# A change to a kernel

A Trainium2 kernel in raw Bass. Each change is traced through the code before it is run; then its result is given, and at the end why.

## The inputs

The reference program's inputs, by name, type and shape:

~~~text
x: float32 [1250, 512]
src: int32 [40000]
dst: int32 [40000]
edge_weight: float32 [40000]
L0_gnn_W_self: float32 [512, 512]
L0_gnn_W_neigh: float32 [512, 512]
L0_gnn_bias: float32 [512]
L0_gnn_gamma: float32 [512]
L0_gnn_beta: float32 [512]
L0_mix_Wq: float32 [512, 512]
L0_mix_bq: float32 [512]
L0_mix_Wk: float32 [512, 512]
L0_mix_bk: float32 [512]
L0_mix_Wv: float32 [512, 512]
L0_mix_bv: float32 [512]
L0_mix_Wo: float32 [512, 512]
L0_mix_bo: float32 [512]
L0_mix_W1: float32 [512, 256]
L0_mix_b1: float32 [256]
L0_mix_W2: float32 [256, 512]
L0_mix_b2: float32 [512]
L0_mix_g1: float32 [512]
L0_mix_be1: float32 [512]
L0_mix_g2: float32 [512]
L0_mix_be2: float32 [512]
L0_ffn_Wg: float32 [512, 16]
L0_ffn_bg: float32 [16]
L0_ffn_We: float32 [16, 512, 512]
L0_ffn_be: float32 [16, 512]
L1_gnn_W_conv: float32 [512, 128]
L1_gnn_b_conv: float32 [128]
L1_gnn_W_lin: float32 [128, 512]
L1_gnn_b_lin: float32 [512]
L1_mix_Wq: float32 [512, 512]
L1_mix_bq: float32 [512]
L1_mix_Wk: float32 [512, 512]
L1_mix_bk: float32 [512]
L1_mix_Wv: float32 [512, 512]
L1_mix_bv: float32 [512]
L1_mix_Wo: float32 [512, 512]
L1_mix_bo: float32 [512]
L1_mix_temperature: float32 [1]
L1_ffn_ln_g: float32 [512]
L1_ffn_ln_b: float32 [512]
L1_ffn_w_r: float32 [8, 512]
L1_ffn_b_r: float32 [8]
L1_ffn_W1: float32 [8, 512, 2048]
L1_ffn_b1: float32 [8, 2048]
L1_ffn_W2: float32 [8, 2048, 512]
L1_ffn_b2: float32 [8, 512]
~~~

## The kernel

This version passes the check below. Parts that the changes do not touch are left out, as marked.

~~~python
# ... lines 1 to 3 stand in the diff
from concourse import mybir
ALU = mybir.AluOpType
ACT = mybir.ActivationFunctionType
F32 = mybir.dt.float32
F32R = mybir.dt.float32r
I32 = mybir.dt.int32
U32 = mybir.dt.uint32
BF16 = mybir.dt.bfloat16
AX_X = mybir.AxisListType.X
P = 128
D = 512
KD = D // P
NODES = 1250
NT = 125
T = NODES // NT
HEADS, DH = 8, 64
LN_EPS = 1e-5
FLOW_EPS = 1e-6
EDGES = 40000
BANK = 12
# ... lines 24 to 33 stand in the diff
REST = EDGES - FULL * P
DST = NB * BUCKET
# ... lines 36 to 44 stand in the diff
CELL = QUARTER * BANK
UNITS = [(0, 0, 1), (0, 1, BANKS)] + [(n, 0, min(BANKS, BLOCKS - n * BANKS)) for n in range(1, -(-BLOCKS // BANKS))]
MADE = 17
# ... lines 48 to 52 left out
SLOT_TILES = (2 * NODES + EXPERTS * (P - 1)) // P
class Steps:
    def __init__(self, engine, semaphore):
        self.engine, self.semaphore = engine, semaphore
        self.before, self.done, self.round, self.per_round = 0, 0, None, 0
    def count(self):
        if self.round is None:
            return self.before + self.done
        return self.round * self.per_round + (self.before + self.done)
    def step(self, instruction):
        instruction.then_inc(self.semaphore, 1)
        self.done += 1
    def settle(self):
        self.engine.wait_ge(self.semaphore, self.count())
    def link(self, instruction):
        self.step(instruction)
        self.settle()
    @contextmanager
    def rounds(self, n, per_round):
        self.before, self.done = self.before + self.done, 0
        with self.engine.Fori(0, n) as j:
            self.round, self.per_round = j, per_round
            yield j
            assert self.done == per_round, (self.done, per_round)
        self.before, self.done, self.round = self.before + n * per_round, 0, None
def staggered(steps, per_round, first, second, third, n=T, ways=2):
    first(0, 0)
    first(1, 1)
    second(0, 0)
    first(2, 2 % ways)
    second(1, 1)
    third(0, 0)
    rounds = (n - 3) // ways
    with steps.rounds(rounds, per_round) as j:
        for i in range(2, 2 + ways):
            t = j * ways + i
            first(t + 1, (i + 1) % ways)
            second(t, i % ways)
            third(t - 1, (i - 1) % ways)
    for t in range(2 + ways * rounds, n):
        if t + 1 < n:
            first(t + 1, (t + 1) % ways)
        second(t, t % ways)
        third(t - 1, (t - 1) % ways)
    third(n - 1, (n - 1) % ways)
# ... lines 98 to 103 left out
def nothing(t, u):
# ... lines 105 to 107 left out
def tile(a, t):
    return a[0:NT, t, :] if isinstance(t, int) else a[0:NT, bass.ds(t, 1), :].squeeze(1)
def column(a, t):
    return a[0:NT, t:t + 1] if isinstance(t, int) else a[0:NT, bass.ds(t, 1)]
ROW_CUTS = (slice(0, 112), slice(112, NT))
def tile_rows(cut, t):
    return slice(t * NT + cut.start, t * NT + cut.stop)
# ... lines 115 to 118 left out
class Memory:
    def __init__(self, nc, stack, prefix=""):
        self.nc, self.stack, self.prefix, self.numbers = nc, stack, prefix, []
        if prefix:
            stack.callback(self.clear)
    def sb(self, name, shape, dtype=F32):
        return self.stack.enter_context(self.nc.sbuf_tensor(self.prefix + name, shape, dtype))
    def psum(self, name, shape, dtype=F32):
        return self.stack.enter_context(self.nc.psum_tensor(self.prefix + name, shape, dtype))
    def sem(self, name):
        semaphore = self.stack.enter_context(self.nc.semaphore(self.prefix + name))
        self.numbers.append(semaphore.num)
        return semaphore
    def clear(self):
        first = self.numbers[0]
        for i, number in enumerate(self.numbers):
            if i + 1 == len(self.numbers) or self.numbers[i + 1] != number + 1:
                self.nc.gpsimd.sem_clear(range(first, number + 1))
                first = self.numbers[min(i + 1, len(self.numbers) - 1)]
class Norm:
    def __init__(self, m, name):
# ... lines 140 to 142 left out
        self.var_ready = m.sem(name + "_var_ready")
        self.std_ready = m.sem(name + "_std_ready")
# ... lines 145 to 152 left out
    def variance(self, nc, steps, t=None):
# ... lines 154 to 165 left out
        steps.engine.wait_ge(self.std_ready, 1 if t is None else t + 1)
# ... lines 167 to 178 left out
class Cut:
    def __init__(self, arena):
        self.arena, self.used = arena, 0
    def take(self, *shape):
        size = math.prod(shape)
        part = self.arena[:, self.used:self.used + size]
# ... lines 185 to 190 left out
class Positions:
    def __init__(self, nc, m, qkv, work, work2, turned, mixed_w, banks):
        cut = Cut(qkv[:].rearrange("p a t d -> p (a t d)"))
        self.hot = cut.take(NB * EP // 2).bitcast(BF16).rearrange("p (k n) -> p k n", k=BLOCKS)
        self.chosen = cut.take(BANKS, NB * BANK)
        self.same, self.from_own, self.from_bucket = (cut.take(CELL)[0:CELL] for _ in range(3))
        self.resume, self.upto, self.minus, self.prefix, self.over = (
            cut.take(QUARTERS, BLOCKS)[0:CELL] for _ in range(5))
        self.prefix_i = cut.take(QUARTERS, BLOCKS)[0:CELL].bitcast(I32)
        self.base_h = cut.take(QUARTERS * BLOCKS)[0:CELL].bitcast(BF16).rearrange("p (h q k) -> p h q k", h=2, q=QUARTERS)
# ... lines 201 to 203 left out
        self.groups, self.own_groups, self.groups_upto, self.last = (cut.take(QUARTERS)[0:CELL] for _ in range(4))
        self.groups_i = cut.take(QUARTERS)[0:CELL].bitcast(I32)
# ... lines 206 to 212 left out
        self.weight, self.low, self.block, self.src_f, self.rank = pieces[4:9]
# ... lines 214 to 217 left out
        self.before, self.ones = m.sb("before_h", [P, P], BF16), m.sb("ones_h", [P, P], BF16)
# ... lines 219 to 221 left out
        self.ps = banks.rearrange("p (u j) n -> p u j n", u=2)
        self.ps_count, self.ps_prefix = (banks[0:CELL, bank, 0:QUARTERS * BLOCKS].rearrange("p (q k) -> p q k", q=QUARTERS)
                                         for bank in (4, 6))
        self.ps_total, self.ps_first = banks[0:CELL, 5, 0:QUARTERS], banks[0:CELL, 7, 0:QUARTERS]
# ... lines 226 to 228 left out
        self.s = {n: m.sem("po_" + n) for n in names.split()}
    def load(self, sp, A, g):
        s = self.s
        for to, name, arrived in ((self.dst_i, "dst", s["dst_loaded"]), (self.src_i, "src", s["loaded"]),
                                  (self.weight, "edge_weight", s["loaded"])):
            sp.dma_start(to[:, 0:FULL], A[name][0:FULL * P].rearrange("(p e) -> p e", e=FULL)).then_inc(arrived, 16)
            if name == "dst":
                sp.wait_ge(s["padded"], 3)
            sp.dma_start(to[0:REST, FULL:FULL + 1], A[name][FULL * P:EDGES].rearrange("(p e) -> p e", e=1)).then_inc(arrived, 16)
        sp.wait_ge(s["made"], 1)
        sp.dma_start(g.sorted_edges.rearrange("(p s) f -> p s f", p=P), self.fill).then_inc(s["filled"], 16)
        for cut in ROW_CUTS:
            sp.dma_start(g.x[cut], A["x"].rearrange("(t p) d -> p t d", p=NT)[cut]).then_inc(g.x_loaded, 16)
    def constants(self, nc, pool, g):
        s = self.s
        nc.gpsimd.memset(self.fill, -1.0).then_inc(s["made"], 1)
        nc.gpsimd.memset(self.ones[:], 1.0).then_inc(s["made"], 1)
        nc.gpsimd.memset(g.ones[:], 1.0).then_inc(s["made"], 1)
        nc.gpsimd.memset(g.ident[:], 0.0).then_inc(s["made"], 1)
# ... lines 248 to 253 left out
        same, from_own = (a.rearrange("p (b e) -> p b e", b=QUARTER) for a in (self.same, self.from_own))
# ... lines 255 to 268 left out
        nc.gpsimd.tensor_copy(self.ident_h, g.ident[:]).then_inc(s["made"], 1)
# ... lines 270 to 277 left out
    def scatter(self, nc, pool, g):
        s = self.s
        pool.wait_ge(s["filled"], 16)
        for i, (n, first, last) in enumerate(UNITS):
            pool.wait_ge(s["slots_made"], i + 1)
            for e in range(n * SECTION + first * BANK, min(n * SECTION + last * BANK, FULL + 1)):
                rows = P if e < FULL else REST
                nc.gpsimd.indirect_dma_start(
                    g.sorted_edges, bass.IndirectOffsetOnAxis(ap=self.edge_slot[0:rows, e:e + 1], axis=0),
                    self.records[0:rows, e, :], None).then_inc(g.scattered, 16)
        pool.wait_ge(g.scattered, 16 * (FULL + 1))
    def mark(self, nc, dve, c):
# ... lines 290 to 292 left out
        v.memset(self.weight[:, FULL:EP], 0.0).then_inc(s["padded"], 1)
# ... lines 294 to 301 left out
    def record_weights(self, nc, dve, c):
        s, v, r = self.s, nc.vector, slice(0, P)
        dve.wait_ge(s["loaded"], 64)
# ... lines 305 to 311 left out
    def record_places(self, nc, dve, c):
# ... lines 313 to 316 left out
        c.step(v.scalar_tensor_tensor(records[r, :, 0], self.block[r], -float(NT), self.src_f[r], ALU.mult, ALU.add))
        c.link(v.scalar_tensor_tensor(records[r, :, 1], self.block[r], float(BUCKET), self.low[r], ALU.mult, ALU.add))
    def bases(self, nc, dve, c, g):
# ... lines 320 to 323 left out
        flat = [a.rearrange("p q k -> p (q k)") for a in (self.upto, self.resume, self.ps_count, self.minus)]
        v.tensor_tensor_scan(flat[0], flat[1], flat[2], 0.0, ALU.mult, ALU.add).then_inc(s["cumulated"], 1)
        v.tensor_scalar(flat[3], flat[2], -1.0, None, ALU.mult).then_inc(s["negated"], 1)
# ... lines 327 to 333 stand in the diff
        v.tensor_tensor_scan(self.groups_upto, g.ones[0:CELL, 0:QUARTERS], self.own_groups, 0.0, ALU.mult,
                             ALU.add).then_inc(s["grouped"], 1)
        dve.wait_ge(s["prefixed"], 1)
        c.link(v.tensor_copy(self.prefix_i, self.ps_prefix))
        c.link(v.tensor_scalar(self.prefix_i, self.prefix_i, 255, None, ALU.bitwise_and))
        c.link(v.tensor_copy(self.base_h[:, 1], self.prefix_i))
        c.link(v.tensor_tensor(self.over, self.ps_prefix, self.base_h[:, 1], ALU.subtract))
        dve.wait_ge(s["offset"], 1)
        first = self.ps_first.unsqueeze(2).broadcast_to([CELL, QUARTERS, BLOCKS])
        v.scalar_tensor_tensor(self.base_h[:, 0], first, float(GROUP), self.over, ALU.mult, ALU.add).then_inc(s["base_made"], 1)
        c.link(v.tensor_tensor(self.last, self.ps_first, self.groups, ALU.add))
    def count_groups(self, nc, dve, g):
        v, s = nc.vector, self.s
        for q in range(QUARTERS):
            v.tensor_scalar(self.past[:, q, :], g.iota[0:CELL, 0:NG], self.last[:, q:q + 1], None,
                            ALU.is_ge).then_inc(s["past_made"], 1)
    def take_table(self, nc, dve, c, g):
        v, s = nc.vector, self.s
        dve.wait_ge(s["tabled"], 1)
        c.link(v.tensor_scalar(self.table, self.ps_table, float(NB - 1), float(BUCKET), ALU.min, ALU.mult))
        c.link(v.tensor_copy(g.group_offset[0:1, :], self.table))
    def ranks(self, nc, dve, c, units):
        s, v, r = self.s, nc.vector, slice(0, P)
        for i in units:
            n, first, last = UNITS[i]
# ... lines 359 to 375 left out
    def count(self, pe, g):
# ... lines 377 to 386 left out
        pe.matmul(self.ps_total, self.same, self.upto[:, :, BLOCKS - 1], start=True, stop=True).then_inc(s["totalled"], 1)
        prefix = self.ps_prefix.rearrange("p q k -> p (q k)")
# ... lines 389 to 393 left out
        pe.matmul(self.ps_first, self.from_bucket, self.own_groups, start=True, stop=False)
        pe.matmul(self.ps_first, g.ones[0:CELL, 0:CELL], self.groups_upto, start=False, stop=True).then_inc(s["offset"], 1)
        pe.wait_ge(s["base_made"], 1)
        pe.wait_ge(s["past_made"], QUARTERS)
        for i, (n, first, last) in enumerate(UNITS):
# ... lines 399 to 414 left out
class Shared:
    def __init__(self, nc, stack):
        m = Memory(nc, stack)
        self.x, self.xn = None, m.sb("xn_rows", [P, T, D])
        self.ones, self.ident = m.sb("ones", [P, P]), m.sb("ident", [P, P])
        self.before, self.iota = m.sb("before", [P, P]), m.sb("iota", [P, ONE_HOT])
# ... lines 421 to 423 left out
        self.group_offset = m.sb("group_offset", [1, NG], I32)
        self.x_loaded = m.sem("x_loaded")
# ... lines 426 to 432 stand in the diff
        self.slot_out = nc.dram_tensor("slot_out", ((SLOT_TILES + 1) * P, D), F32).ap()
def load_matrix(sp, buffer, matrix, arrived):
    sp.dma_start(buffer[:], matrix.rearrange("(k p) n -> p k n", p=P)).then_inc(arrived, 16)
def load_row(sp, buffer, vector, arrived):
    sp.dma_start(buffer[:], vector.partition_broadcast(P)).then_inc(arrived, 16)
def flow_attention(nc, A, g, arena):
    with ExitStack() as stack:
        m = Memory(nc, stack, "fa_")
        beta = m.sb("beta", [P, D])
        cut = Cut(arena)
# ... lines 443 to 448 left out
        w = {n: m.sb(n, [P, KD, D]) for n in ("Wq", "Wk", "Wv")}
        w["Wo"] = wo
        rows = {n: m.sb(n, [P, D]) for n in ("bq", "bk", "bv", "be1")}
        rows["b2"] = b2
        after = Cut(arena[:, 2 * T * DST + T * D:])
# ... lines 454 to 456 left out
        turned = m.sb("turned", [P, 2, KD, NT])
# ... lines 458 to 464 left out
        ps_a, ps_b, ps_c, ps_k, ps_q = (banks[:, i, :] for i in range(2, 7))
# ... lines 466 to 473 left out
        s = {n: m.sem(n) for n in names.split()}
        block = stack.enter_context(nc.Block(no_gpsimd_drain=True))
        side_out = w["Wv"]
        late_turned, late_bank = k[:, 0:2, 0:KD * NT], banks[:, 7, 0:KD * NT]
        late_outputs = (ps_k, ps_q)
        def out(ps, t_rows=NT):
            return ps[0:NT, :]
        @block.sync
        def _(sp):
            positions.load(sp, A, g)
            for n in ("Wq", "Wk", "Wv"):
                load_matrix(sp, w[n], A["L0_mix_" + n], s["weights"])
            for n in ("g1", "be1", "bq", "bk", "bv", "g2", "be2", "bo", "b2"):
                load_row(sp, rows[n], A["L0_mix_" + n], s["weights"])
            load_row(sp, beta, A["L0_gnn_beta"], s["weights"])
            load_matrix(sp, w["Wo"], A["L0_mix_Wo"], s["weights"])
            load_matrix(sp, w1, A["L0_mix_W1"], s["weights"])
            load_matrix(sp, w2, A["L0_mix_W2"], s["weights"])
            sp.dma_start(b1[:], A["L0_mix_b1"].rearrange("(k p) -> p k", p=P), allow_slow_non_contiguous=True).then_inc(s["weights"], 16)
            sp.wait_ge(s["weights"], 16 * 17)
# ... lines 494 to 500 stand in the diff
            sp.dma_start(g.slot_rows.rearrange("(n p) d -> p n d", p=P),
                         positions.zeros[:].unsqueeze(1).broadcast_to([P, g.slot_tiles, D])).then_inc(positions.s["zeroed"], 16)
# ... lines 503 to 514 stand in the diff
            positions.constants(nc, pool, g)
# ... lines 516 to 522 stand in the diff
            nc.gpsimd.memset(b2, 0.0).then_inc(s["cleared"], 1)
            pool.wait_ge(s["cleared"], 1 + T + 1)
        @block.vector
        def _(dve):
            v = nc.vector
            c = Steps(dve, s["chain"])
# ... lines 529 to 535 left out
            dve.wait_ge(g.x_loaded, 16 * len(ROW_CUTS))
# ... lines 537 to 547 left out
            def prepare(t, u):
# ... lines 549 to 551 left out
                v.tensor_tensor(work[r, u, :], work[r, u, :], rows["be1"][r, :], ALU.add).then_inc(s["in_ready"], 1)
            def add_bias(name, ps, to, t):
                dve.wait_ge(s[name + "_done"], t + (3 if name == "v" else 1))
                v.tensor_tensor(tile(to, t), out(ps), rows["b" + name][r, :], ALU.add).then_inc(s[name + "_out"], 1)
# ... lines 556 to 635 left out
            def attended(t, u):
                dve.wait_ge(s["d_done"], t + 3)
                c.link(v.tensor_tensor(work2[r, u, :], out((ps_b, ps_c)[u]), rows["bo"][r, :], ALU.add))
                v.tensor_tensor(tile(v_, t), work2[r, u, :], tile(g.xn, t), ALU.add).then_inc(s["d_out"], 1)
# ... lines 640 to 649 left out
            def prepare_ff(t, u):
# ... lines 651 to 653 left out
                v.tensor_tensor(work[r, u, :], work[r, u, :], rows["be2"][r, :], ALU.add).then_inc(s["f_in"], 1)
            def add_up(t, u):
                c.link(v.tensor_tensor(work2[r, u, :], tile(v_, t), rows["b2"][r, :], ALU.add))
                dve.wait_ge(s["f_done"], t + 3)
                v.tensor_tensor(work2[r, u, :], work2[r, u, :], ps_c[r, :], ALU.add).then_inc(s["f_out"], 1)
# ... lines 659 to 673 left out
        def _(act):
            n1.root(nc, act)
            for t in range(T):
                act.wait_ge(s["lifted"], 1)
                nc.scalar.activation(tile(g.xn, t), tile(g.x, t), ACT.Identity, bias=column(lift, t),
                                     scale=column(n1.rstd, t)).then_inc(s["normed"], 1)
            n2.root(nc, act)
            def copy_turned(done, ready, used, t, u):
                act.wait_ge(done, t + 3)
                act.wait_ge(used, t + 1)
                nc.scalar.copy(turned[:, u].rearrange("p k n -> p (k n)"), ps_t[:, u, 0:KD * NT]).then_inc(ready, 1)
            def evacuate(t, u):
                copy_turned(s["turned_out"], s["turned_ready"], s["v_done"], t, u)
            def sigmoids(t, u):
                for name, to in (("q", q), ("k", k)):
                    act.wait_ge(s[name + "_out"], t + 2)
                    nc.scalar.activation(tile(to, t), tile(to, t), ACT.Sigmoid).then_inc(s[name + "_ready"], 1)
            a = Steps(act, s["allocated"])
            staggered(a, 0, evacuate, sigmoids, nothing)
            def side(t):
                u = t % 2
                act.wait_ge(s["side_turned"], t + 1)
# ... lines 696 to 705 stand in the diff
            nc.scalar.activation(to_sink[0:NT], to_sink[0:NT], ACT.Sigmoid).then_inc(s["exponent"], 1)
            nc.scalar.activation(share[0:NT], to_source[0:NT], ACT.Exp).then_inc(s["exponent"], 1)
            for i in range(KD):
                act.wait_ge(s["mix_done"], i + 1)
                nc.scalar.copy(mixed_w[:, i, :], (ps_b, ps_c)[i % 2]).then_inc(s["mix_out"], 1)
            def clear(part):
                n = part.shape[1] // D
                nc.scalar.copy(part.rearrange("p (n d) -> p n d", n=n),
                               positions.zeros[:].unsqueeze(1).broadcast_to([P, n, D])).then_inc(s["act_cleared"], 1)
# ... lines 715 to 727 stand in the diff
            behind_mix += [wo.rearrange("p k d -> p (k d)")[:, i * 2 * D:(i + 1) * 2 * D] for i in range(2)]
            behind_mix += [kv_t.rearrange("p k n -> p (k n)"), k_sum, q_sum]
            behind_attend = [arena[:, at:at + 2 * D] for at in range(0, T * D, 2 * D)]
            behind_attend += [mixed_w.rearrange("p k d -> p (k d)")[:, i * 2 * D:(i + 1) * 2 * D] for i in range(2)]
            copy_d(0)
            for t in range(T):
                if t + 1 < T:
                    copy_d(t + 1)
                for part in SIDE_IN_ATTEND.get(t, ()):
# ... lines 737 to 744 left out
            def gelu(t, u):
                act.wait_ge(s["h_done"], t + 3)
                act.wait_ge(s["f_done"], t + 1)
                nc.scalar.activation(hidden[:, u, 0, :], ps_a[:, 0:NT], ACT.Gelu, bias=b1[:, 0:1]).then_inc(s["h_ready"], 1)
                nc.scalar.activation(hidden[:, u, 1, :], ps_b[:, 0:NT], ACT.Gelu, bias=b1[:, 1:2]).then_inc(s["h_ready"], 1)
# ... lines 750 to 765 left out
        def _(pe):
            for n in ("turned_out", "v_done", "scaled_used", "w_used", "d_turned", "d_done", "f_turned", "h_done", "f_done"):
                pe.sem_inc(s[n], 2)
            pe.sem_inc(s["q_out"], 1)
            pe.sem_inc(s["k_out"], 1)
            pe.sem_inc(s["v_out"], 1)
            pe.sem_inc(s["d_out"], 1)
            pe.sem_inc(s["f_out"], 1)
            pe.sem_inc(s["h_ready"], 2)
# ... lines 775 to 777 left out
            ones = g.ones[0:NT, :]
            def turn(ready, done, source):
# ... lines 780 to 790 left out
            def project(t, u):
                pe.wait_ge(s["turned_ready"], t + 1)
                for name, ps in (("q", ps_a), ("k", ps_b), ("v", ps_c)):
                    pe.wait_ge(s[name + "_out"], t + 1)
                    linear(ps, u, w["W" + name]).then_inc(s[name + "_done"], 1)
# ... lines 796 to 802 left out
            pe.matmul(ps_q, ones, q_sum[0:NT, :], start=True, stop=True)
            pe.wait_ge(s["k_summed"], T - 1)
            pe.matmul(ps_k, ones, k_sum[0:NT, :], start=True, stop=True).then_inc(s["sums_done"], 1)
# ... lines 806 to 812 stand in the diff
                    last = pe.transpose(ps_t[:, u, i * NT:(i + 1) * NT], g.xn[0:NT, t, i * P:(i + 1) * P],
# ... lines 814 to 828 stand in the diff
                pe.wait_ge(s["scaled_ready"], t * 2 + 2)
                pe.matmul(ps_q, ones, work[0:NT, u, :], start=is_tile(t, 0), stop=is_tile(t, T - 1))
                pe.matmul(ps_k, ones, work2[0:NT, u, :], start=is_tile(t, 0),
                          stop=is_tile(t, T - 1)).then_inc(s["scaled_used"], 1)
                if is_tile(t, T - 1):
                    pe.wait_ge(s["scaled_used"], T + 2)
                    pe.sem_inc(s["sums2_done"], 1)
# ... lines 836 to 842 stand in the diff
                for i in range(KD):
                    last = pe.matmul(ps_a[:, i * P:(i + 1) * P], work[0:NT, u, i * P:(i + 1) * P],
                                     tile(k, t)[:, i * P:(i + 1) * P], start=is_tile(t, 0) and i == 0,
                                     stop=is_tile(t, T - 1), skip_group_check=True)
                last.then_inc(s["w_used"], 1)
                if is_tile(t, T - 1):
                    pe.wait_ge(s["w_used"], T + 2)
                    pe.sem_inc(s["kv_done"], 1)
            staggered(b, 0, nothing, products, nothing)
# ... lines 852 to 858 left out
            def attend(t, u):
# ... lines 860 to 862 left out
                linear((ps_b, ps_c)[u], u, mixed_w).then_inc(s["d_done"], 1)
            def late_side(t, part):
                if part == "turn":
                    pe.wait_ge(s["side_ready"], t)
                    for i in range(KD):
                        last = pe.transpose(late_bank[:, i * NT:(i + 1) * NT], g.xn[0:NT, t, i * P:(i + 1) * P], g.ident[0:NT, 0:NT])
# ... lines 869 to 882 stand in the diff
                if t + 1 < T:
                    turn_d(t + 1, (t + 1) % 2)
                attend(t, t % 2)
                for part in SIDE_IN_ATTEND.get(t, ()):
                    late_side(*part)
            for part in SIDE_BEHIND_ATTEND:
                late_side(*part)
# ... lines 890 to 906 left out
            for t in range(T):
# ... lines 908 to 911 left out
                    ff_down(t - 1, (t - 1) % 2)
                for part in SIDE_IN_FF.get(t, ()):
                    late_side(*part)
# ... lines 915 to 934 stand in the diff
        @block.sync
        def _(sp):
# ... lines 937 to 950 stand in the diff
            def build_rows(t, u):
# ... lines 952 to 960 stand in the diff
        def _(dve):
            v = nc.vector
            dve.wait_ge(first_loaded, 16)
            def build_columns(t, u):
# ... lines 965 to 970 stand in the diff
            def add(t, u):
# ... lines 972 to 982 stand in the diff
            last.then_inc(chain, 1)
            dve.wait_ge(chain, 1)
        @block.scalar
        def _(act):
            act.wait_ge(first_loaded, 16)
            def scale(t, u):
                if is_tile(t, FIRST):
                    act.wait_ge(loaded, 16)
# ... lines 991 to 1017 stand in the diff
class Experts:
    def __init__(self, nc, A, stack, arena):
        m = Memory(nc, stack, "ex_")
        self.up, self.down = A["L1_ffn_W1"], A["L1_ffn_W2"]
        self.weights = arena
        self.b1, self.turned = m.sb("b1", [P, EXPERTS * FT]), m.sb("turned", [P, KD, P])
# ... lines 1024 to 1027 left out
        self.loaded = {(u, part): m.sem(f"loaded{u}_{part}") for u in range(2) for part in ("up", "down")}
    def load(self, sp, e, u):
        up, down = (w[e] if isinstance(e, int) else w[bass.ds(e, 1)].squeeze(0) for w in (self.up, self.down))
        at = 2 * u * HALF
        sp.dma_start(self.weights[:, at:at + HALF].rearrange("p (k f) -> p k f", k=KD),
                     up.rearrange("(k p) f -> p k f", p=P)).then_inc(self.loaded[u, "up"], 16)
        sp.dma_start(self.weights[:, at + HALF:at + 2 * HALF].rearrange("p (f d) -> p f d", f=FT),
                     down.rearrange("(f p) d -> p f d", p=P)).then_inc(self.loaded[u, "down"], 16)
# ... lines 1036 to 1087 left out
def scatter_rows(nc, g, choices):
    for i in choices:
        n, t = divmod(i, T)
        nc.gpsimd.indirect_dma_start(
            g.slot_rows, bass.IndirectOffsetOnAxis(ap=g.slots[0:NT, n, t:t + 1], axis=0),
            g.xn[0:NT, t, :], None).then_inc(g.rows_scattered, 16)
def turned_in(nc, out, turned, x):
    for k in range(KD):
        last = nc.scalar.activation(out[:, k, :], turned[:, k, :], ACT.Identity, bias=x.ln_b[:, k:k + 1], scale=x.ln_g[:, k:k + 1])
    return last
def nodes(nc, A, g, x, arena, weights, counts, h):
    with ExitStack() as stack:
        m = Memory(nc, stack, "no_")
        def at(first, *shape):
            size = math.prod(shape)
            part = arena[:, first:first + size]
# ... lines 1104 to 1112 left out
        bq, bk, bv, b_lin, bo = (at(early + (18 + i) * D, D) for i in range(5))
# ... lines 1114 to 1123 left out
        normed, turned = m.sb("normed", [P, 2, D]), m.sb("turned", [P, 2, KD * NT])
        qw, kw, both = m.sb("qw", [P, 2, D]), m.sb("kw", [P, 2, D]), m.sb("both", [P, D])
        scaled, turned_row, b1_rows, conv_spread = kw, qw, both[:, 0:P], both[:, P:2 * P]
# ... lines 1127 to 1136 left out
        qk, q_sum, k_sum, sink, alloc, comp, scale, tmp = small
# ... lines 1138 to 1146 left out
        whole, shift = m.sb("whole", [P, T]), m.sb("shift", [P, T])
# ... lines 1148 to 1154 left out
        s = {n: m.sem(n) for n in names.split()}
# ... lines 1156 to 1162 left out
        def _(sp):
            for cut in ROW_CUTS:
                sp.dma_start(g.x[cut], g.own.rearrange("(t p) d -> p t d", p=NT)[cut]).then_inc(s["own_in"], 16)
# ... lines 1166 to 1217 left out
        def _(act):
# ... lines 1219 to 1223 left out
            def ec_normal(t):
# ... lines 1225 to 1227 left out
                nc.scalar.activation(normed[r, t % 2, :], tile(g.x, t), ACT.Identity, bias=column(n1.lift, t),
                                     scale=n1.rstd(t)).then_inc(s["ec_normed"], 1)
# ... lines 1230 to 1262 left out
            def lift(t):
                act.wait_ge(s["h_ready"], t + 1)
                nc.scalar.activation(tile(g.xn, t), tile(g.x, t), ACT.Identity, bias=column(shift, t),
                                     scale=n1.second(t)).then_inc(s["rows_made"], 1)
                nc.scalar.activation(tile(g.x, t), tile(g.x, t), ACT.Identity, bias=column(n1.lift, t),
                                     scale=column(whole, t)).then_inc(s["lifted"], 1)
# ... lines 1269 to 1281 left out
        def _(dve):
            v = nc.vector
            c = Steps(dve, s["chain"])
# ... lines 1285 to 1406 left out
            def out(t):
                dve.wait_ge(s["out_done"], t + 1)
                dve.wait_ge(s["pooled"], 2 * t + 2)
                v.tensor_tensor(tile(g.x, t), tile(g.x, t), y_bank(t), ALU.add).then_inc(s["out_taken"], 1)
                dve.wait_ge(s["out_taken"], t + 1)
                n1.take_twice(v, c, tile(g.x, t), t)
                c.step(n1.lifted(v, t))
                c.step(v.tensor_scalar(column(whole, t), n1.rstd(t), 1.0, None, ALU.add))
                c.link(v.tensor_scalar(column(shift, t), n1.mean(t), -1.0, n1.second(t), ALU.mult, ALU.mult))
                dve.sem_inc(s["h_ready"], 1)
# ... lines 1417 to 1485 left out
            own = [gate_of[n][r, :] for n in range(2)]
# ... lines 1487 to 1494 left out
        def _(pe):
# ... lines 1496 to 1500 left out
            def arrived(key):
# ... lines 1502 to 1512 left out
            def product(t):
                if t >= 3:
                    pe.wait_ge(s["taken"], t - 2)
                for b in range(T):
                    last = pe.matmul(banks[r, t % 3, :], counts[r, b, t * NT:(t + 1) * NT], g.xn[r, b, :],
                                     start=(b == 0), stop=(b == T - 1))
                last.then_inc(s["product_done"], 1)
# ... lines 1520 to 1639 left out
                turn_tile(("row", t), tile(g.xn, t))
# ... lines 1641 to 1657 left out
def expert_tiles(nc, A, g, x):
    with ExitStack() as stack:
        m = Memory(nc, stack, "et_")
        turned, hidden_t = x.turned, m.sb("hidden_t", [P, FT, P])
# ... lines 1662 to 1762 left out
        def _(act):
# ... lines 1764 to 1779 left out
            for t in range(T):
                act.wait_ge(g.gathered[t], 16)
                nc.scalar.activation(g.xn[0:NT, t, :], g.xn[0:NT, t, :], ACT.Copy,
                                     scale=g.gates[0:NT, 1, t:t + 1]).then_inc(s["high_scaled"], 1)
# ... lines 1784 to 1847 left out
def program(nc, A):
    with ExitStack() as stack:
# ... lines 1850 to 1852 left out
        rows = arena[:, 2 * T * DST:2 * T * DST + T * D].rearrange("p (t d) -> p t d", t=T)
# ... lines 1854 to 1867 left out
    arrays, A = {}, {}
# ... lines 1869 to 1874 left out
        A[name] = nc.dram_tensor(name, a.shape, _mybir.dt.from_np(a.dtype), kind="ExternalInput").ap()
# ... lines 1876 to 1879 left out
~~~

## The check

Each version is built for the chip and then run in the instruction-level simulator with its race detector on. The run must end, and the outputs must be finite and agree with the reference within bounds. A version can fail by a data race, a semaphore race, a deadlock, NaN or inf, wrong values, a read of memory that it has not written, or a refusal by the build. The simulator fills memory that was never written with NaN and refuses most reads of bytes that still belong to an earlier tile.

## Change 1, to the kernel above

~~~diff
--- before.py
+++ after.py
@@ -1,3 +1,4 @@
+import itertools
 import math
 from contextlib import ExitStack, contextmanager
 import concourse.bass as bass
@@ -24,10 +25,12 @@
 EP = -(-EDGES // (P * BANK)) * BANK
 BUCKET = 32
 NB = -(-NODES // BUCKET)
-GROUP = 256
+GROUP = 384
 NG = (EDGES + NB * (GROUP - 1)) // GROUP
 NG += NG % 2
 CHUNKS = GROUP // P
+THIRD = 171, 9
+assert all(n * THIRD[0] >> THIRD[1] == n // CHUNKS for n in range(EDGES // P + CHUNKS + 1))
 SLOTS_PER_P = NG * CHUNKS
 ONE_HOT = T * BUCKET
 FULL = EDGES // P
@@ -36,9 +39,9 @@
 BANKS = 4
 SECTION = BANKS * BANK
 SIDE = (3, 6)
-SIDE_IN_ATTEND = {0: ((6, "turn"),), 1: ((6, 0),), 3: ((6, 1), (7, "turn")), 5: ((7, 0),), 7: ((7, 1), (8, "turn"))}
-SIDE_BEHIND_ATTEND = ((8, 0), (8, 1), (9, "turn"))
-SIDE_IN_FF = {2: ((9, 0),), 4: ((9, 1),)}
+SIDE_IN_ATTEND = {0: ((6, "turn"),), 2: ((6, "map"),), 3: ((7, "turn"),), 5: ((7, "map"),), 7: ((8, "turn"),)}
+SIDE_BEHIND_ATTEND = ((8, "map"), (9, "turn"))
+SIDE_IN_FF = {3: ((9, "map"),)}
 BLOCKS = EP // BANK
 QUARTERS = 4
 QUARTER = NB // QUARTERS
@@ -327,7 +330,9 @@
         dve.wait_ge(s["totalled"], 1)
         c.link(v.tensor_scalar(self.groups, self.ps_total, float(GROUP - 1), None, ALU.add))
         c.link(v.tensor_copy(self.groups_i, self.groups))
-        c.link(v.tensor_scalar(self.groups_i, self.groups_i, 8, None, ALU.logical_shift_right))
+        c.link(v.tensor_scalar(self.groups_i, self.groups_i, 7, None, ALU.logical_shift_right))
+        c.link(v.tensor_scalar(self.groups_i, self.groups_i, THIRD[0], None, ALU.mult))
+        c.link(v.tensor_scalar(self.groups_i, self.groups_i, THIRD[1], None, ALU.logical_shift_right))
         c.link(v.tensor_copy(self.groups, self.groups_i))
         v.tensor_scalar(self.own_groups, self.groups, self.first_row[:, 0:1], None, ALU.mult).then_inc(s["grouped"], 1)
         dve.wait_ge(s["grouped"], 1)
@@ -426,7 +431,6 @@
         self.scattered, self.rows_scattered = m.sem("scattered"), m.sem("rows_scattered")
         self.low_gathered, self.gathered = ([m.sem(f"{n}{t}") for t in range(T)] for n in ("low_gathered", "gathered"))
         self.slot_tiles = SLOT_TILES + 2
-        self.neighbour = nc.dram_tensor("neighbour", (NODES, D), F32).ap()
         self.own = nc.dram_tensor("own", (NODES, D), F32).ap()
         self.sorted_edges = nc.dram_tensor("sorted_edges", (NG * GROUP, 4), F32).ap()
         self.slot_rows = nc.dram_tensor("slot_rows", (self.slot_tiles * P, D), F32).ap()
@@ -494,7 +498,6 @@
             sp.wait_ge(g.x_loaded, 32)
             sp.wait_ge(s["v_done"], T + 2)
             sp.wait_ge(s["q_out"], T + 1)
-            load_matrix(sp, w["Wq"], A["L0_gnn_W_neigh"], s["late_weights"])
             load_matrix(sp, w["Wk"], A["L0_gnn_W_self"], s["late_weights"])
             load_row(sp, rows["bq"], A["L0_gnn_bias"], s["late_weights"])
             sp.wait_ge(positions.s["made"], MADE)
@@ -503,12 +506,11 @@
             sp.dma_start(g.slot_out.rearrange("(n p) d -> p n d", p=P),
                          positions.zeros[:].unsqueeze(1).broadcast_to([P, SLOT_TILES + 1, D])).then_inc(positions.s["zeroed"], 16)
             for t in range(T):
-                for i, to in enumerate((g.neighbour, g.own)):
-                    sp.wait_ge(s["side_copied"], 2 * t + i + 1)
-                    for cut in ROW_CUTS:
-                        sp.dma_start(to[tile_rows(cut, t)], side_out[cut, 2 * (t % 2) + i, :]).then_inc(s[f"side_stored{t % 2}"], 16)
-            sp.wait_ge(s["side_stored0"], 32 * T)
-            sp.wait_ge(s["side_stored1"], 32 * T)
+                sp.wait_ge(s["side_copied"], t + 1)
+                for cut in ROW_CUTS:
+                    sp.dma_start(g.own[tile_rows(cut, t)], side_out[cut, t % 2, :]).then_inc(s[f"side_stored{t % 2}"], 16)
+            sp.wait_ge(s["side_stored0"], 16 * T)
+            sp.wait_ge(s["side_stored1"], 16 * T)
             sp.wait_ge(positions.s["zeroed"], 32)
         @block.gpsimd
         def _(pool):
@@ -516,7 +518,7 @@
             positions.scatter(nc, pool, g)
             for t in range(T):
                 if t == T - 1:
-                    pool.wait_ge(s["side_done"], 2 * T)
+                    pool.wait_ge(s["side_done"], T)
                     nc.gpsimd.memset(qkv[:, 1, 0:2], 0.0).then_inc(s["cleared"], 1)
                 pool.wait_ge(s["f_out"], t + 2)
                 nc.gpsimd.memset(v_[:, t, :], 0.0).then_inc(s["cleared"], 1)
@@ -696,10 +698,9 @@
                 act.wait_ge(s["v_done"], T + 2)
                 nc.scalar.copy(turned[:, u].rearrange("p k n -> p (k n)"), ps_t[:, u, 0:KD * NT]).then_inc(s["side_ready"], 1)
                 if t >= 2:
-                    act.wait_ge(s[f"side_stored{u}"], 64 * (t // 2))
-                for i, ps in enumerate((ps_a, ps_b)):
-                    act.wait_ge(s["side_done"], 2 * t + i + 1)
-                    nc.scalar.copy(side_out[0:NT, 2 * u + i, :], ps[0:NT, :]).then_inc(s["side_copied"], 1)
+                    act.wait_ge(s[f"side_stored{u}"], 32 * (t // 2))
+                act.wait_ge(s["side_done"], t + 1)
+                nc.scalar.copy(side_out[0:NT, u, :], out((ps_a, ps_b)[u])).then_inc(s["side_copied"], 1)
             for t in range(SIDE[1]):
                 side(t)
             act.wait_ge(s["clipped"], 1)
@@ -715,13 +716,12 @@
             def late_side(t, part):
                 if part == "turn":
                     act.wait_ge(s["side_turned"], t + 1)
-                    act.wait_ge(s["side_done"], 2 * t - 2)
+                    act.wait_ge(s["side_done"], t - 1)
                     nc.scalar.copy(late_turned[:, t % 2, :], late_bank).then_inc(s["side_ready"], 1)
                     return
-                if part == 0:
-                    act.wait_ge(s[f"side_stored{t % 2}"], 64 * (t // 2))
-                act.wait_ge(s["side_done"], 2 * t + part + 1)
-                nc.scalar.copy(side_out[0:NT, 2 * (t % 2) + part, :], late_outputs[part][0:NT, :]).then_inc(s["side_copied"], 1)
+                act.wait_ge(s[f"side_stored{t % 2}"], 32 * (t // 2))
+                act.wait_ge(s["side_done"], t + 1)
+                nc.scalar.copy(side_out[0:NT, t % 2, :], out(late_outputs[t % 2])).then_inc(s["side_copied"], 1)
             def copy_d(t):
                 copy_turned(s["d_turned"], s["d_ready"], s["d_done"], t, t % 2)
             behind_mix = [arena[:, at:at + 2 * D] for at in range(T * D + 2 * D, 2 * T * D, 2 * D)]
@@ -806,7 +806,7 @@
             def side(t):
                 u = t % 2
                 if t == 0:
-                    pe.wait_ge(s["late_weights"], 48)
+                    pe.wait_ge(s["late_weights"], 32)
                     pe.wait_ge(s["q_out"], T + 1)
                     pe.wait_ge(s["k_out"], T + 1)
                 for i in range(KD):
@@ -814,15 +814,12 @@
                                         g.ident[0:NT, 0:NT])
                 last.then_inc(s["side_turned"], 1)
                 pe.wait_ge(s["side_ready"], t + 1)
-                for n, (ps, weight) in enumerate(((ps_a, w["Wq"]), (ps_b, w["Wk"]))):
-                    if t:
-                        pe.wait_ge(s["side_copied"], 2 * t - 1 + n)
-                    for i in range(KD):
-                        last = pe.matmul(ps[0:NT, :], turned[:, u, i, :], weight[:, i, :], start=(i == 0),
-                                         stop=(n == 0 and i == KD - 1))
-                    if n == 1:
-                        last = pe.matmul(ps[0:NT, :], g.ones[0:1, 0:NT], rows["bq"][0:1, :], start=False, stop=True)
-                    last.then_inc(s["side_done"], 1)
+                if t >= 2:
+                    pe.wait_ge(s["side_copied"], t - 1)
+                ps = (ps_a, ps_b)[u]
+                for i in range(KD):
+                    pe.matmul(ps[0:NT, :], turned[:, u, i, :], w["Wk"][:, i, :], start=(i == 0), stop=False)
+                pe.matmul(ps[0:NT, :], g.ones[0:1, 0:NT], rows["bq"][0:1, :], start=False, stop=True).then_inc(s["side_done"], 1)
             for t in range(SIDE[0]):
                 side(t)
             def add_scaled(t, u):
@@ -836,7 +833,7 @@
             staggered(b, 0, nothing, add_scaled, nothing)
             for t in range(SIDE[0], SIDE[1]):
                 side(t)
-            pe.wait_ge(s["side_copied"], 2 * SIDE[1])
+            pe.wait_ge(s["side_copied"], SIDE[1])
             def products(t, u):
                 pe.wait_ge(s["w_ready"], t + 1)
                 pe.matmul(ps_e, ones, tile(share, t), start=is_tile(t, 0), stop=is_tile(t, T - 1))
@@ -869,14 +866,11 @@
                     last.then_inc(s["side_turned"], 1)
                     return
                 pe.wait_ge(s["side_ready"], t + 1)
-                pe.wait_ge(s["side_copied"], 2 * t - 1 + part)
-                weight, ps = w[("Wq", "Wk")[part]], late_outputs[part]
+                pe.wait_ge(s["side_copied"], t - 1)
+                ps = late_outputs[t % 2]
                 for i in range(KD):
-                    last = pe.matmul(ps[0:NT, :], late_turned[:, t % 2, i * NT:(i + 1) * NT], weight[:, i, :], start=(i == 0),
-                                     stop=(part == 0 and i == KD - 1))
-                if part == 1:
-                    last = pe.matmul(ps[0:NT, :], g.ones[0:1, 0:NT], rows["bq"][0:1, :], start=False, stop=True)
-                last.then_inc(s["side_done"], 1)
+                    pe.matmul(ps[0:NT, :], late_turned[:, t % 2, i * NT:(i + 1) * NT], w["Wk"][:, i, :], start=(i == 0), stop=False)
+                pe.matmul(ps[0:NT, :], g.ones[0:1, 0:NT], rows["bq"][0:1, :], start=False, stop=True).then_inc(s["side_done"], 1)
             turn_d = turn(s["d_in"], s["d_turned"], work)
             turn_d(0, 0)
             for t in range(T):
@@ -915,20 +909,34 @@
             ff_down(T - 1, (T - 1) % 2)
             pe.wait_ge(s["h_ready"], T * 2 + 2)
 def adjacency(nc, A, g, x, arena):
-    BUFS = 4
-    FIRST = 12
+    BUFS, BANKS_USED = 4, 3
+    PARTS = ("turn",) + tuple(range(KD))
+    BEGIN, PITCH = 8, (13, 5)
+    steps = {BEGIN + i * PITCH[0] // PITCH[1]: (t, part) for i, (t, part) in enumerate(itertools.product(range(T), PARTS))}
+    assert len(steps) == T * len(PARTS) and max(steps) + 1 < NG
+    FIRST = 8
     with ExitStack() as stack:
         m = Memory(nc, stack, "ad_")
         edges = m.sb("edges", [P, SLOTS_PER_P, 4])
         to = m.sb("to", [P, BUFS, CHUNKS, ONE_HOT], F32R)
         row, row_high, row_low = (m.sb(n, [P, BUFS, CHUNKS, P], F32R) for n in ("row", "row_high", "row_low"))
-        ps = m.psum("ps", [P, BUFS, 2, 512])
+        w_neigh, turned = m.sb("w_neigh", [P, KD, D]), m.sb("turned", [P, KD * NT])
+        ps = m.psum("ps", [P, BANKS_USED, 2, 512])
+        ps_turned, ps_map = m.psum("ps_turned", [P, D]), m.psum("ps_map", [P, D])
         ps_w, ps_c = ps[:, :, 0, :], ps[:, :, 1, :]
         totals = arena[:, 0:2 * T * DST].rearrange("p (m b n) -> p m b n", m=2, b=T)
         weights = totals[:, 0]
-        first_loaded, loaded, columns_made, rows_made, scaled, used, added, chain, arrived = (m.sem(n) for n in (
-            "first_loaded", "loaded", "columns_made", "rows_made", "scaled", "used", "added", "chain", "arrived"))
+        first_loaded, loaded, columns_made, rows_made, scaled, low_scaled, used, added, chain, arrived = (m.sem(n) for n in (
+            "first_loaded", "loaded", "columns_made", "rows_made", "scaled", "low_scaled", "used", "added", "chain", "arrived"))
+        map_loaded, side_turned, side_ready, side_done, side_copied = (m.sem(n) for n in (
+            "map_loaded", "side_turned", "side_ready", "side_done", "side_copied"))
         block = stack.enter_context(nc.Block(no_gpsimd_drain=True))
+        def pool_rows(t):
+            return CHUNKS - t % 2
+        def pool_scales(t):
+            return t % 4 == 1
+        def pool_scaled(t):
+            return (t + 3) // 4
         def field(t, c, f):
             s = t * CHUNKS + c
             return edges[:, s, f:f + 1] if isinstance(s, int) else edges[:, bass.ds(s, 1), f:f + 1].squeeze(1)
@@ -937,14 +945,14 @@
             sorted_edges, cut = g.sorted_edges.rearrange("(p s) f -> p s f", p=P), FIRST * CHUNKS
             sp.dma_start(edges[:, 0:cut], sorted_edges[:, 0:cut]).then_inc(first_loaded, 16)
             sp.dma_start(edges[:, cut:], sorted_edges[:, cut:]).then_inc(loaded, 16)
+            load_matrix(sp, w_neigh, A["L0_gnn_W_neigh"], map_loaded)
             sp.wait_ge(loaded, 16)
-            for cut in ROW_CUTS:
-                sp.dma_start(g.xn[cut], g.neighbour.rearrange("(t p) d -> p t d", p=NT)[cut]).then_inc(arrived, 16)
+            sp.wait_ge(map_loaded, 16)
             late = 2 * T * DST + T * D
             load_row(sp, arena[:, late:late + D], A["L0_gnn_gamma"], arrived)
             sp.dma_start(arena[0:EXPERTS_0, late + 2 * D:late + 3 * D], A["L0_ffn_Wg"]).then_inc(arrived, 16)
             sp.dma_start(x.gate_b[:], A["L0_ffn_bg"].rearrange("(e a) -> e a", a=1)).then_inc(arrived, 16)
-            sp.wait_ge(arrived, 80)
+            sp.wait_ge(arrived, 48)
         @block.gpsimd
         def _(pool):
             pool.wait_ge(first_loaded, 16)
@@ -952,9 +960,13 @@
                 if t == FIRST:
                     pool.wait_ge(loaded, 16)
                 pool.wait_ge(used, t + 1)
-                for c in range(CHUNKS):
+                for c in range(pool_rows(t)):
                     last = nc.gpsimd.tensor_scalar(row[:, u, c, :], g.iota[:, 0:P], field(t, c, 0), None, ALU.is_equal)
                 last.then_inc(rows_made, 1)
+                if pool_scales(t):
+                    pool.wait_ge(rows_made, t + 1)
+                    nc.gpsimd.tensor_tensor(row_low[:, u, 0, :], row[:, u, 0, :].bitcast(F32),
+                                            field(t, 0, 3).broadcast_to([P, P]), ALU.mult).then_inc(low_scaled, 1)
             for t in range(NG):
                 build_rows(t, t % BUFS)
         @block.vector
@@ -965,6 +977,8 @@
                 if t == FIRST:
                     dve.wait_ge(loaded, 16)
                 dve.wait_ge(used, t + 1)
+                for c in range(pool_rows(t), CHUNKS):
+                    v.tensor_scalar(row[:, u, c, :], g.iota[:, 0:P], field(t, c, 0), None, ALU.is_equal)
                 for c in range(CHUNKS):
                     last = v.tensor_scalar(to[:, u, c, :], g.iota[:], field(t, c, 1), None, ALU.is_equal)
                 last.then_inc(columns_made, 1)
@@ -972,11 +986,11 @@
                 at = dve.value_load(g.group_offset[0:1, t:t + 1] if isinstance(t, int)
                                     else g.group_offset[0:1, bass.ds(t, 1)], min_val=0, max_val=DST - BUCKET)
                 dve.wait_ge(used, t + (BUFS + 1))
-                dve.wait_ge(added, t + BUFS)
+                dve.wait_ge(added, t + BANKS_USED)
                 part = totals[:, :, :, bass.ds(at, BUCKET)]
-                v.tensor_tensor(part, part, ps[:, u, :, 0:ONE_HOT].rearrange("p m (b n) -> p m b n", b=T), ALU.add).then_inc(added, 1)
+                v.tensor_tensor(part, part, ps[:, t % BANKS_USED, :, 0:ONE_HOT].rearrange("p m (b n) -> p m b n", b=T), ALU.add).then_inc(added, 1)
             in_turn(build_columns, add, NG, BUFS)
-            dve.wait_ge(added, NG + BUFS)
+            dve.wait_ge(added, NG + BANKS_USED)
             for b in range(T):
                 own = weights[0:NT, b, b * NT:(b + 1) * NT]
                 last = v.tensor_tensor(own, own, g.ident[0:NT, 0:NT], ALU.add)
@@ -991,27 +1005,61 @@
                 act.wait_ge(rows_made, t + 1)
                 act.wait_ge(columns_made, t + 1)
                 for c in range(CHUNKS):
-                    nc.scalar.activation(row_high[:, u, c, :], row[:, u, c, :].bitcast(F32), ACT.Copy, scale=field(t, c, 2))
-                    last = nc.scalar.activation(row_low[:, u, c, :], row[:, u, c, :].bitcast(F32), ACT.Copy, scale=field(t, c, 3))
+                    last = nc.scalar.activation(row_high[:, u, c, :], row[:, u, c, :].bitcast(F32), ACT.Copy, scale=field(t, c, 2))
+                    if c or not pool_scales(t):
+                        last = nc.scalar.activation(row_low[:, u, c, :], row[:, u, c, :].bitcast(F32), ACT.Copy, scale=field(t, c, 3))
                 last.then_inc(scaled, 1)
-            staggered(Steps(act, chain), 0, nothing, scale, nothing, NG, BUFS)
+            def side(t, part):
+                if part == "turn":
+                    act.wait_ge(side_turned, t + 1)
+                    act.wait_ge(side_done, t)
+                    nc.scalar.copy(turned[:], ps_turned[:, 0:KD * NT]).then_inc(side_ready, 1)
+                if part == KD - 1:
+                    act.wait_ge(side_done, t + 1)
+                    nc.scalar.copy(tile(g.xn, t), ps_map[0:NT, :]).then_inc(side_copied, 1)
+            for t in range(NG):
+                scale(t, t % BUFS)
+                if t - 1 in steps:
+                    side(*steps[t - 1])
         @block.tensor
         def _(pe):
             pe.sem_inc(used, BUFS)
-            pe.sem_inc(added, BUFS)
+            pe.sem_inc(added, BANKS_USED)
             def product(t, u):
+                b = t % BANKS_USED
                 pe.wait_ge(columns_made, t + 1)
                 pe.wait_ge(added, t + 1)
                 pe.wait_ge(rows_made, t + 1)
                 for c in range(CHUNKS):
-                    pe.matmul(ps_c[:, u, 0:ONE_HOT], row[:, u, c, :], to[:, u, c, :], start=(c == 0), stop=(c == CHUNKS - 1))
+                    pe.matmul(ps_c[:, b, 0:ONE_HOT], row[:, u, c, :], to[:, u, c, :], start=(c == 0), stop=(c == CHUNKS - 1))
                 pe.wait_ge(scaled, t + 1)
+                if pool_scales(t):
+                    pe.wait_ge(low_scaled, pool_scaled(t))
                 for c in range(CHUNKS):
-                    pe.matmul(ps_w[:, u, 0:ONE_HOT], row_high[:, u, c, :], to[:, u, c, :], start=(c == 0), stop=False)
-                    last = pe.matmul(ps_w[:, u, 0:ONE_HOT], row_low[:, u, c, :], to[:, u, c, :], start=False,
+                    pe.matmul(ps_w[:, b, 0:ONE_HOT], row_high[:, u, c, :], to[:, u, c, :], start=(c == 0), stop=False)
+                    last = pe.matmul(ps_w[:, b, 0:ONE_HOT], row_low[:, u, c, :], to[:, u, c, :], start=False,
                                      stop=(c == CHUNKS - 1))
                 last.then_inc(used, 1)
-            staggered(Steps(pe, chain), 0, nothing, product, nothing, NG, BUFS)
+            def side(t, part):
+                if part == "turn":
+                    if t == 0:
+                        pe.wait_ge(map_loaded, 16)
+                    pe.wait_ge(side_ready, t)
+                    for i in range(KD):
+                        last = pe.transpose(ps_turned[:, i * NT:(i + 1) * NT], g.xn[0:NT, t, i * P:(i + 1) * P], g.ident[0:NT, 0:NT])
+                    last.then_inc(side_turned, 1)
+                    return
+                if part == 0:
+                    pe.wait_ge(side_ready, t + 1)
+                    pe.wait_ge(side_copied, t)
+                last = pe.matmul(ps_map[0:NT, :], turned[:, part * NT:(part + 1) * NT], w_neigh[:, part, :], start=(part == 0),
+                                 stop=(part == KD - 1))
+                if part == KD - 1:
+                    last.then_inc(side_done, 1)
+            for t in range(NG):
+                product(t, t % BUFS)
+                if t in steps:
+                    side(*steps[t])
 FT = DFF // P
 FC = DFF // D
 HALF = KD * DFF
~~~

### Trace

**1. Hunks, in order.**
- Imports: `itertools`.
- Constants: `GROUP` 256→384, so `CHUNKS` 3, plus `THIRD`. `NG`, `SLOTS_PER_P` and `sorted_edges` follow.
- Side schedule: one "map" replaces parts 0 and 1.
- `bases`: a shift by 8 becomes shift 7, multiply 171, shift 9 on `groups_i`.
- `g.neighbour` is removed, with its stores and its load.
- Flow attention: `late_weights` 48→32, `side_copied` and `side_done` once per tile, `side_stored` halved, and `ps_a`/`ps_b` or `ps_k`/`ps_q` alternate by tile.
- Adjacency: three PSUM pairs, `ps_turned`, `ps_map`, `w_neigh`, `turned`; rows shared by Pool and DVE, some `row_low` on Pool, side work on PE and ACT.

**2. Sizes.** NODES 1250 and BUCKET 32 give NB = 40. NG = (40000 + 40·383)//384 = 55320//384 = 144, already even. `sorted_edges` has 144·384 = 55296 rows = 128·432, and SLOTS_PER_P = 432. The rearrange fits.

**3. Division by 3.** The largest n is (40000+383)>>7 = 315, and the assert covers 0 to 315. n·171/512 exceeds n/3 by n/1536, at most 0.21, less than the 1/3 of room. The product 53865 is below 2^24, so the fp32 ALU holds it exactly. Each added operation is a `c.link`, which settles before the next. `groups` is correct.

**4. Other users of GROUP.** Does anything else rest on it being 256? `bases` splits the prefix: `tensor_scalar(self.prefix_i, ..., 255, None, ALU.bitwise_and)`, then `over = ps_prefix - base_h[:, 1]`, a multiple of 256. Then `base_h[:, 0] = first * GROUP + over`. `base_h` is `.bitcast(BF16)`, which has 8 significant bits.
- Before: the sum was 256·m. The largest slot is below 196·256 = 50176, so m < 196 and every value was exact.
- After: the sum is 384·first + 256·m = 128·(3·first + 2m). The bracket has the parity of `first` and reaches up to 432. An odd bracket above 256 needs 9 bits, so it is not representable.
- Above 32768 the bf16 spacing is 256. Each base with odd `first` is rounded by 128: 128·261 = 33408 becomes 33280 (bracket 260), and 128·263 becomes 128·264.

**5. Are such bases reached?** 40000 edges need at least 40000/384 = 104.2, so 105 groups. Some slots must therefore lie above 32768. With about 1000 edges per bucket, each bucket takes 3 groups, so bucket 29 has first = 87 and bracket 261. Buckets 31, 33 and later odd ones do too. The edge data are not printed, but for any ordinary spread several buckets start at an odd group past 85. `record_places` and `ranks` are partly left out, but `self.base_h` is the printed product handed on by `base_made`, and its rounding happens at this write.

**6. Effect.** A base rounded down by 128 puts edges in the previous bucket's last group. `group_offset` for that group names another bucket, so the columns are added to the wrong destinations. Within one bucket, bracket 261 goes to 260 while 263 goes to 264. Blocks with different `over` thus move in different directions and can leave holes or overwrite records. Holes keep the fill of -1.0. All values remain finite. A shift of 128 from the last used groups stays inside 55296 rows if those are not the final ones, as about 120 of 144 are used.

**7. Flow side work.** For t≥2, `side_stored` waits for 32·(t//2): two DMAs of 16 per tile of that parity. The end value is 5·32 = 160 = 16·T. Tile 0 to `ps_a` and tile 1 to `ps_b` follow the `q_out` and `k_out` waits. Tile t≥2 waits for `side_copied` ≥ t-1, meaning tile t-2 was copied. `products` waits for 6 copies. Late map 6 (`ps_k`) needs 5, and map 8 needs 7, so tile 6 is out of `ps_k`. The late turn's ACT wait of t-1 frees `late_turned[t % 2]` from tile t-2. The removed `Wq` load took its 16 with it: 48→32. These counts close.

**8. Adjacency banks.** Six banks of `ps` plus two single ones make eight. `added` begins at 3. Product 0 waits for 1; product 3 waits for 4, hence add 0; product 143 waits for 144, hence add 140. `add(t)` waits for `used` ≥ t+5, product t's own increment after the initial 4. `in_turn` is left out, so whether its t is a Python integer, as `range(pool_rows(t), CHUNKS)` needs, cannot be read.

**9. Rows and scaling.** For odd t Pool builds c = 0, 1 and DVE builds c = 2; both first wait for `used` ≥ t+1. PE and ACT wait for both counters. At t = 1 Pool scales c = 0 after `rows_made` ≥ 2, and PE waits for `low_scaled` ≥ (1+3)//4 = 1. At t = 141 it waits for 36, which is the 36th such group. Pool touches SBUF only.

**10. Side schedule there.** Steps run from 8 to 8+49·13//5 = 135, with gaps of 2 or 3. PE turns tile 0 at 8, ACT copies after scale(9), PE begins the map at 10. scale(9) needs rows for 9, which need product 5, already issued before step 8. No cycle. `turned` is rewritten after `side_done` ≥ t; `ps_map` restarts after `side_copied` ≥ t. The copy to `g.xn` tile t follows `side_done` ≥ t+1, past its transposes. PE matmuls complete in program order, as the Trainium skill's page "TensorE: Matmul & The Clock Gate" states.

**11. Space.** SBUF in this scope grows by roughly 22 KiB; the total cannot be formed from the printed lines.

**12. Weighing.** The semaphore counts and bank reuse close. The bf16 high half of the base does not: it relied on a multiple of 256, and 384 breaks that above 32768. The fault is arithmetic and independent of schedule. It should show as finite but misplaced edges, hence wrong values. The unseen builder questions (space, `in_turn`) rank below it.

Verdict before the run: it gives wrong values (chance of passing: 6 in 100).

### Result

The version failed with a data race.

~~~text
RaceCondition: Single-core race (core 0)
WRITE(sorted_edges) without proper synchronization with prior op WRITE(sorted_edges) that updates scattered to 16, but this WRITE only waited on scattered >= 0. Both are SDMA packets (numbered per (queue, engine) ring, over the whole run, in the order their producers registered them): prior is packet #0 on SWDGE queue 0 (qPoolDynamic) engine 12; current is packet #64 on SWDGE queue 0 (qPoolDynamic) engine 12: same ring (engine 12), but no packet from #0 up to (not including) #64 carries DMB or WB, and a bit on the later packet itself orders nothing before it. Remedy: DMB or WB on the earlier p [cut]
Prior Instruction I-155 :  PL DMACopy out=[dt.float32@sorted_edges_set:[[4, 55296], [1, 4]]] in=[dt.float32@fa_records_set:[[1296, 128], [1, 4]], dt.uint32@fa_edge_slot_set:[[324, 128], [1, 1]], R[Pool_last_index_153]] queue=qPoolDynamic mode=Copy oob_is_err=True cce_op=AluOpType.bypass single_packet=False ant_dge_precooked=False  update:S[scattered]+=16
Current Instruction I-349 :  PL DMACopy out=[dt.float32@sorted_edges_set:[[4, 55296], [1, 4]]] in=[dt.float32@fa_records_set+256:[[1296, 128], [1, 4]], dt.uint32@fa_edge_slot_set+64:[[324, 128], [1, 1]], R[Pool_last_index_347]] queue=qPoolDynamic mode=Copy oob_is_err=True cce_op=AluOpType.bypass single_packet=False ant_dge_precooked=False  update:S[scattered]+=16
~~~

## Trying a fix

Steps 4 to 6 found this fault. The prior write I-155 scatters column 0 of `edge_slot` (block 0), the current I-349 column 64 (block 5); both name a `sorted_edges` row. Bases of 128 times 263 and 265 both round to 264. The repair must split the full base at 256.

~~~diff
--- before.py
+++ after.py
@@ -340,11 +340,12 @@
                              ALU.add).then_inc(s["grouped"], 1)
         dve.wait_ge(s["prefixed"], 1)
-        c.link(v.tensor_copy(self.prefix_i, self.ps_prefix))
+        c.link(v.tensor_copy(self.over, self.ps_prefix))
+        dve.wait_ge(s["offset"], 1)
+        first = self.ps_first.unsqueeze(2).broadcast_to([CELL, QUARTERS, BLOCKS])
+        c.link(v.scalar_tensor_tensor(self.over, first, float(GROUP), self.over, ALU.mult, ALU.add))
+        c.link(v.tensor_copy(self.prefix_i, self.over))
         c.link(v.tensor_scalar(self.prefix_i, self.prefix_i, 255, None, ALU.bitwise_and))
         c.link(v.tensor_copy(self.base_h[:, 1], self.prefix_i))
-        c.link(v.tensor_tensor(self.over, self.ps_prefix, self.base_h[:, 1], ALU.subtract))
-        dve.wait_ge(s["offset"], 1)
-        first = self.ps_first.unsqueeze(2).broadcast_to([CELL, QUARTERS, BLOCKS])
-        v.scalar_tensor_tensor(self.base_h[:, 0], first, float(GROUP), self.over, ALU.mult, ALU.add).then_inc(s["base_made"], 1)
+        v.tensor_tensor(self.base_h[:, 0], self.over, self.base_h[:, 1], ALU.subtract).then_inc(s["base_made"], 1)
         c.link(v.tensor_tensor(self.last, self.ps_first, self.groups, ALU.add))
     def count_groups(self, nc, dve, g):
~~~

The low half is now the whole base masked to at most 255, and the high half is 256 times at most 215, so both fit eight significant bits and their sum is exact. Slots become distinct. The patch adds one linked step and no memory; each instruction reads at most one PSUM tensor. Left-out users of the halves likely only add them. The main remaining risk is a fault in the adjacency phase that the early stop hid. Chance of passing: 77 in 100.

The patched version passed the check.

The run confirms that, with the whole base split at 256, the race is gone and the outputs agree; the patched version was not run on a chip. It does not show which bases collided: 263 and 265 are an example. The patch cures the fault and keeps every part of the change. It gives up the overlap of the masking with the wait for `offset`. No other printed place needs mending.

## Why change 1 failed

bf16 holds 8 significant bits. With `GROUP = 256` the high half was 256·m with m below 196, so it was exact and every slot was unique. `scatter` waits for `g.scattered` only after all its indirect DMAs, so uniqueness alone kept the writes apart. A chip would be harmed: slots are wrong, and one record of each duplicate is lost. The Trainium skill's page "DMA: Bandwidth & Descriptors" states that two DMAs are ordered only by a wait on the first one's completion semaphore, not by a shared engine or queue.

The trace in hindsight. Steps 4 and 5 reached the cause. Step 6 fell short in the consequence. It tried brackets 261 and 263, which part, wrote "leave holes or overwrite records", and treated the overwriting only as wrong data.

No step visited `scatter`, where the sole wait for the completion of its indirect DMAs is `pool.wait_ge(g.scattered, 16 * (FULL + 1))`. There a duplicate slot is an unordered double write before any output is compared, so step 12 ranked wrong values first. Its claim that the fault is "independent of schedule" holds only for the slots: they are fixed by arithmetic, but which record of a duplicate survives depends on the order in which the writes land.

Step 6's spill into the previous bucket holds only for bases whose `over` is 0: where these are rounded down by 128, the records in the bucket's first 128 slots enter the previous bucket's last group. A base with a larger `over` that is rounded down stays in its own bucket. The unseen questions of step 12, space and `in_turn`, did not stop the patched version, which leaves those lines unchanged.

To carry over. When a constant that feeds a high/low split stored in bf16 stops being a multiple of the split's modulus, recheck that every stored half is exact. If the result is a scatter index, follow it to the DMAs: where no wait separates them, a rounded index that repeats is a data race before it is a wrong value.
